# A change to a kernel

A Trainium2 kernel in Tile for eight cores. Each change is traced through the code before it is run; then its result is given, and at the end why.

## The inputs

From the reference program:

~~~python
kernel_name = 'mk_conv_attn_hybrid_d2_conv_nchw256_r2_5fb6e2'
~~~

The reference program's inputs, by name, type and shape, before any split over the cores:

~~~text
x: bfloat16 [8, 128, 32, 32]
L0_conv_bn_gamma: bfloat16 [128]
L0_conv_bn_beta: bfloat16 [128]
L0_conv_bn_mean: bfloat16 [128]
L0_conv_bn_var: bfloat16 [128]
L0_conv_dw_w: bfloat16 [128]
L0_conv_pw_w: bfloat16 [384, 128]
L0_conv_out_w: bfloat16 [128, 128]
L0_conv_out_b: bfloat16 [128]
L1_attn_w_qkv: bfloat16 [384, 128]
L1_attn_w_proj: bfloat16 [128, 128]
L1_attn_qn_w: bfloat16 [2]
L1_attn_kn_w: bfloat16 [2]
L1_ffn_Wr: bfloat16 [128, 8]
L1_ffn_br: bfloat16 [8]
L1_ffn_W1: bfloat16 [8, 128, 128]
L1_ffn_b1: bfloat16 [8, 128]
L1_ffn_g1: bfloat16 [8, 128]
L1_ffn_be1: bfloat16 [8, 128]
L1_ffn_m1: bfloat16 [8, 128]
L1_ffn_v1: bfloat16 [8, 128]
L1_ffn_W2: bfloat16 [8, 128, 128]
L1_ffn_b2: bfloat16 [8, 128]
L1_ffn_g2: bfloat16 [8, 128]
L1_ffn_be2: bfloat16 [8, 128]
L1_ffn_m2: bfloat16 [8, 128]
L1_ffn_v2: bfloat16 [8, 128]
L1_ffn_Wo: bfloat16 [8, 128, 128]
L1_ffn_bo: bfloat16 [8, 128]
~~~

## The kernel

This version passes the check below.

~~~python
from contextlib import ExitStack
import ml_dtypes
import numpy as np
from concourse import mybir
F32 = mybir.dt.float32
BF = mybir.dt.bfloat16
ALU = mybir.AluOpType
ACTF = mybir.ActivationFunctionType
AX = mybir.AxisListType
NB = 8
EARLY = 3
LANES = 5
DMAFROM = 2
GROUPS = [list(range(8))]
RING = (3, 2)
MB = 3
SAFE = 60.0
GUARD = 2
def input_shard_spec():
    return {"x": (("core_a", "core_b", "hbm"), None, None, None)}
def _consts():
    p = np.arange(128)
    ident = np.eye(128)
    qmask = ((p[:, None] % 32) // 2 == np.arange(16)[None, :]) * 1.0
    onehot = (p[:, None] // 32 == np.arange(4)[None, :]) * 1.0
    j = np.arange(64)
    m1 = (64 + j[None, :] >= p[:, None]) * 1.0
    m0 = (j[None, :] >= (p[:, None] % 64)) * 1.0
    a = np.concatenate([ident, qmask, onehot, m0, m1], axis=1)
    kt = np.arange(8)
    sel = ((p % 32)[:, None, None] == 4 * kt[None, :, None] + (p // 32)[None, None, :]) * 1.0
    pk = np.where((p >= 32) & (p < 40), p - 32, p)
    sel8 = np.broadcast_to((pk[:, None, None] == kt[None, :, None]), (128, 8, 128)) * 1.0
    return (
        a.astype(ml_dtypes.bfloat16),
        sel.reshape(128, 1024).astype(ml_dtypes.bfloat16),
        sel8.reshape(128, 1024).astype(ml_dtypes.bfloat16),
        sel8[:8].reshape(8, 1024).astype(np.float32),
    )
def kernel(tc, ins, outs):
    nc = tc.nc
    V, S, PE, G = nc.vector, nc.scalar, nc.tensor, nc.gpsimd
    ca, csel, csel8, csel8f = _consts()
    d_ca = nc.inline_tensor(ca, name="k_ca")
    d_sel = nc.inline_tensor(csel, name="k_sel")
    d_sel8 = nc.inline_tensor(csel8, name="k_sel8")
    d_sel8f = nc.inline_tensor(csel8f, name="k_sel8f")
    d_cm = nc.inline_tensor(np.triu(np.full((128, 128), -1e30), 1).astype(ml_dtypes.bfloat16), name="k_cm")
    d_r = [nc.dram_tensor("r_bounce%d" % i, [4, 32, 128], BF) for i in range(NB)]
    x = ins["x"]
    out = outs[0].rearrange("b c h w -> c b (h w)")
    with (
        tc.sbuf_pool(name="const", bufs=1) as cp,
        tc.sbuf_pool(name="work", bufs=2) as wp,
        tc.psum_pool(name="misc", bufs=1) as mp,
        ExitStack() as fast,
    ):
        turn = [0]
        slow = [False]
        e0p = fast.enter_context(tc.sbuf_pool(name="e0", bufs=6))
        ep = fast.enter_context(tc.sbuf_pool(name="eoff", bufs=5))
        sp = fast.enter_context(tc.psum_pool(name="sring", bufs=1))
        op = fast.enter_context(tc.psum_pool(name="opool", bufs=1))
        def scap():
            return RING[turn[0] % len(RING)]
        def sbank():
            n, i = scap(), turn[0] % len(RING)
            turn[0] += 1
            return sp.tile([128, n, 512], F32, tag="S%d" % i, name="S"), n
        lane = ["f"]
        def misc(shape, dt=F32):
            return mp.tile(shape, dt, tag="m" + lane[0], name="m")
        x_sb = cp.tile([128, 1024], BF, name="x_sb")
        bnp = cp.tile([128, 5], BF, name="bnp")
        pw_ld = cp.tile([128, 3, 128], BF, name="pw_ld")
        c_a = cp.tile([128, ca.shape[1]], BF, name="c_a")
        bn = [ins["L0_conv_bn_" + k].rearrange("(p o) -> p o", o=1) for k in ("var", "gamma", "beta", "mean")]
        bn.append(ins["L0_conv_dw_w"].rearrange("(p o) -> p o", o=1))
        S.dma_start(out=x_sb[:], in_=x.rearrange("b c h w -> (b c) (h w)"))
        nc.sync.dma_start(out=bnp[:, 0:1], in_=bn[0])
        G.dma_start(out=bnp[:, 1:2], in_=bn[1])
        nc.sync.dma_start(out=pw_ld[:], in_=ins["L0_conv_pw_w"].rearrange("(a p) c -> p a c", p=128))
        S.dma_start(out=bnp[:, 4:5], in_=bn[4])
        G.dma_start(out=bnp[:, 2:3], in_=bn[2])
        nc.sync.dma_start(out=c_a[:], in_=d_ca[:, :])
        S.dma_start(out=bnp[:, 3:4], in_=bn[3])
        sel = cp.tile([128, 8, 128], BF, name="sel")
        G.dma_start(out=sel[:], in_=d_sel[:, :].rearrange("p (a b) -> p a b", a=8))
        wo_ld = cp.tile([128, 2, 128], BF, name="wo_ld")
        nc.sync.dma_start(out=wo_ld[:, 0, :], in_=ins["L0_conv_out_w"][:, :])
        nc.sync.dma_start(out=wo_ld[:, 1, :], in_=ins["L1_attn_w_proj"][:, :])
        pads = cp.tile([128, 128], BF, name="pads")
        V.memset(pads[:], 0.0)
        nc.sync.dma_start(out=pads[0:1, :], in_=ins["L0_conv_out_b"].rearrange("(o p) -> o p", o=1))
        wq_ld = cp.tile([128, 3, 128], BF, name="wq_ld")
        nc.sync.dma_start(out=wq_ld[:], in_=ins["L1_attn_w_qkv"].rearrange("(a p) c -> p a c", p=128))
        sel8 = cp.tile([128, 8, 128], BF, name="sel8")
        nc.sync.dma_start(out=sel8[:], in_=d_sel8[:, :].rearrange("p (a b) -> p a b", a=8))
        qkw = cp.tile([128, 2, 2], BF, name="qkw")
        for i, k in enumerate(("qn", "kn")):
            nc.sync.dma_start(out=qkw[:, i, :], in_=ins[f"L1_attn_{k}_w"][:].partition_broadcast(128))
        wr = cp.tile([128, 8], BF, name="wr")
        nc.sync.dma_start(out=wr[:], in_=ins["L1_ffn_Wr"][:, :])
        brb = cp.tile([128, 8], BF, name="brb")
        nc.sync.dma_start(out=brb[:], in_=ins["L1_ffn_br"][:].partition_broadcast(128))
        bop = cp.tile([128, 128], BF, name="bop")
        V.memset(bop[:], 0.0)
        nc.sync.dma_start(out=bop[0:8, :], in_=ins["L1_ffn_bo"][:, :])
        sel8f = cp.tile([8, 8, 128], F32, name="sel8f")
        nc.sync.dma_start(out=sel8f[:], in_=d_sel8f[:, :].rearrange("p (a b) -> p a b", a=8))
        p8 = cp.tile([8, 10, 128], BF, name="p8")
        for i, k in enumerate(("v1", "v2", "g1", "g2", "b1", "b2", "m1", "m2", "be1", "be2")):
            nc.sync.dma_start(out=p8[:, i, :], in_=ins["L1_ffn_" + k][:, :])
        wl = []
        for k in ("W1", "W2", "Wo"):
            w = cp.tile([128, 8, 128], BF, name="ld_" + k)
            nc.sync.dma_start(out=w[:], in_=ins["L1_ffn_" + k].rearrange("e d h -> d e h"))
            wl.append(w)
        W1l, W2l, Wo = wl
        ident = c_a[:, 0:128]
        qmask = c_a[:, 128:144]
        onehot = c_a[:, 144:148]
        m0 = c_a[:, 148:212]
        m1 = c_a[:, 212:276]
        Kt = cp.tile([128, 1024], BF, name="Kt")
        V6o = cp.tile([128, 8, 64, 6], BF, name="V6o")
        V6d = [cp.tile([128, 4, 16, 6], BF, name=f"V6d{i}") for i in range(4)]
        T = cp.tile([128, 8, 128], F32, name="T")
        wTp = [cp.tile([128, 128], BF, name=f"wTp{i}") for i in range(2)]
        G.memset(V6o[:], 1.0)
        for i in range(4):
            G.memset(V6d[i][:], 0.0)
            G.memset(V6d[i][0:64, :, 0:8, 2:3], 1.0)
            G.memset(V6d[i][64:128, :, 8:16, 2:3], 1.0)
            G.memset(V6d[i][:, :, :, 5:6], 1.0)
        for i in range(2):
            G.memset(wTp[i][:], 0.0)
        eps5 = cp.tile([128, 1], F32, name="eps5")
        V.memset(eps5[:], 1e-5)
        eps6 = cp.tile([128, 1], F32, name="eps6")
        V.memset(eps6[:], 1e-6)
        eps3 = cp.tile([128, 1], F32, name="eps3")
        V.memset(eps3[:], 1e-3)
        S.preload_act_table_set("natural_log_exp_and_others")
        def rsqrt(out_ap, in_ap, eps, shape, scale=1.0):
            n = in_ap.shape[0]
            tmp = wp.tile(shape, F32, tag="rs%d%s" % (shape[1], lane[0]), name="rs")
            S.activation(tmp[0:n], in_ap, ACTF.Ln, bias=eps[0:n], scale=scale)
            S.activation(out_ap, tmp[0:n], ACTF.Exp, scale=-0.5)
        bnf = cp.tile([128, 8], F32, name="bnf")
        rsqrt(bnf[:, 0:1], bnp[:, 0:1], eps5, [128, 1])
        V.tensor_tensor(bnf[:, 1:2], bnp[:, 1:2], bnp[:, 4:5], ALU.mult)
        V.tensor_tensor(bnf[:, 2:3], bnf[:, 0:1], bnf[:, 1:2], ALU.mult)
        V.tensor_tensor(bnf[:, 3:4], bnp[:, 3:4], bnf[:, 2:3], ALU.mult)
        V.tensor_tensor(bnf[:, 4:5], bnp[:, 2:3], bnp[:, 4:5], ALU.mult)
        V.tensor_tensor(bnf[:, 5:6], bnf[:, 4:5], bnf[:, 3:4], ALU.subtract)
        xn = cp.tile([128, 1024], BF, name="xn")
        V.tensor_scalar(xn[:], x_sb[:], bnf[:, 2:3], bnf[:, 5:6], ALU.mult, ALU.add)
        pwT = cp.tile([128, 4, 3, 32], BF, name="pwT")
        tp = misc([128, 3, 128], BF)
        for a in range(3):
            PE.transpose(tp[:, a, :], pw_ld[:, a, :], ident)
        V.tensor_copy(pwT[:].rearrange("p n k c -> p (n k c)"), tp[:].rearrange("p a c -> p (a c)"))
        Q0 = cp.tile([128, 1024], BF, name="Q0")
        K0 = cp.tile([128, 1024], BF, name="K0")
        V0 = cp.tile([128, 8, 128], BF, name="V0")
        pw3 = cp.tile([128, 3, 128], BF, name="pw3")
        for kind in range(3):
            V.tensor_copy(pw3[:, kind, :].rearrange("p (n c) -> p n c", n=4), pwT[:, :, kind, :])
        for kind, dst in ((1, K0), (0, Q0)):
            ps, _ = sbank()
            for h in range(2):
                PE.matmul(ps[:, h, :], lhsT=pw3[:, kind, :], rhs=xn[:, 512 * h : 512 * h + 512], start=True, stop=True)
            (S.copy if kind == 1 else V.tensor_copy)(dst[:].rearrange("p (a b) -> p a b", a=2), ps[:, 0:2, :])
        ps, _ = sbank()
        for t in range(8):
            PE.matmul(ps[:, t // 4, 128 * (t % 4) : 128 * (t % 4) + 128], lhsT=xn[:, 128 * t : 128 * t + 128], rhs=pw3[:, 2, :], start=True, stop=True)
        S.copy(V0[:].rearrange("p (a b) c -> p a (b c)", a=2), ps[:, 0:2, :])
        wqkvT = cp.tile([128, 384], BF, name="wqkvT")
        woT = cp.tile([128, 2, 128], BF, name="woT")
        def late_weights():
            tp = misc([128, 2, 128], BF)
            for a in range(2):
                PE.transpose(tp[:, a, :], wo_ld[:, a, :], ident)
            S.copy(woT[:], tp[:])
            tp = misc([128, 3, 128], BF)
            for a in range(3):
                PE.transpose(tp[:, a, :], wq_ld[:, a, :], ident)
            S.copy(wqkvT[:], tp[:].rearrange("p a c -> p (a c)"))
        prod = cp.tile([128, 2], F32, name="qkprod")
        qmw = cp.tile([128, 16], F32, name="qmw")
        zero = cp.tile([128, 384], BF, name="zero")
        V.memset(zero[:], 0.0)
        def make_qmw():
            V.tensor_tensor(prod[:], qkw[:, 0, :], qkw[:, 1, :], ALU.mult)
            par = cp.tile([128, 2], F32, name="par")
            V.tensor_reduce(par[:], ident.rearrange("p (a d) -> p d a", d=2), AX.X, ALU.add)
            V.tensor_tensor(par[:], par[:], prod[:], ALU.mult)
            col = cp.tile([128, 1], F32, name="qcol")
            V.tensor_reduce(col[:], par[:], AX.X, ALU.add)
            V.tensor_scalar(qmw[:], qmask, col[:], float(1.0 / np.sqrt(2.0)), ALU.mult, ALU.mult)
            G.tensor_copy(qmx[:], qmw[:, :, None].to_broadcast([128, 16, 128]))
        qmx = cp.tile([128, 16, 128], BF, name="qmx")
        shc = cp.tile([128, 2, 8], F32, name="shc")
        def fold_ffn():
            sc = cp.tile([8, 2, 128], F32, name="ffsc")
            sh = cp.tile([8, 2, 128], BF, name="ffsh")
            tmp = cp.tile([8, 2, 128], F32, name="fftmp")
            rsqrt(sc[:].rearrange("p a b -> p (a b)"), p8[:, 0:2, :].rearrange("p a b -> p (a b)"), eps3, [8, 256])
            V.tensor_tensor(sc[:], sc[:], p8[:, 2:4, :], ALU.mult)
            V.tensor_tensor(tmp[:], p8[:, 4:6, :], p8[:, 6:8, :], ALU.subtract)
            V.tensor_tensor(tmp[:], tmp[:], sc[:], ALU.mult)
            V.tensor_tensor(tmp[:], tmp[:], p8[:, 8:10, :], ALU.add)
            yield
            for l, (Wl, Ws) in enumerate(((W1l, W1l), (W2l, W2l))):
                for hf in range(2):
                    yield
                    ps = misc([128, 4, 128])
                    for e in range(4):
                        PE.matmul(ps[:, e, :], lhsT=sel8f[:, 4 * hf + e, :], rhs=sc[:, l, :], start=True, stop=True)
                    V.tensor_tensor(Ws[:, 4 * hf : 4 * hf + 4, :], Wl[:, 4 * hf : 4 * hf + 4, :], ps[:], ALU.mult)
            ps = misc([128, 2, 8])
            for l in range(2):
                PE.matmul(ps[:, l, :], lhsT=tmp[:, l, :], rhs=sel8f[:, :, 0], start=True, stop=True)
            V.tensor_copy(shc[:], ps[:])
        INV = float(1.0 / np.sqrt(32.0))
        units0 = [(n, h) for h in range(2) for n in range(4)]
        E0s = {}
        def cpy(b):
            return S.copy if b < EARLY else V.tensor_copy
        def qk0(b, lo, cnt):
            q = slice(128 * b, 128 * b + 128)
            ps, _ = sbank()
            us = units0[lo : lo + cnt]
            for i in range(4):
                for u, (n, h) in enumerate(us):
                    r = slice(32 * n, 32 * n + 32)
                    kt = 4 * h + i
                    PE.matmul(ps[:, u, 128 * i : 128 * i + 128], lhsT=K0[r, 128 * kt : 128 * kt + 128], rhs=Q0[r, q], start=True, stop=True)
            return ps
        def exp0(b, lo, cnt, ps):
            if lo == 0:
                E0s[b] = e0p.tile([128, 8, 512], BF, tag="E0", name="E0")
            S.activation(E0s[b][:, lo : lo + cnt, :], ps[:, 0:cnt, :], ACTF.Exp, scale=INV)
        def L0(b, both):
            E0 = E0s[b]
            D = misc([128, 128])
            for u, (n, h) in enumerate(units0):
                for i in range(4):
                    kt = 4 * h + i
                    PE.matmul(D[:, 32 * n + 4 * kt : 32 * n + 4 * kt + 4], lhsT=E0[:, u, 128 * i : 128 * i + 128], rhs=onehot, start=True, stop=True)
            yield
            R = wp.tile([128, 128], BF, tag="R", name="R")
            with nc.allow_low_precision(reason="softmax weights are bf16"):
                V.reciprocal(R[:], D[:])
            yield
            tp = misc([128, 128], BF)
            PE.transpose(tp[:], R[:], ident)
            RT = wp.tile([128, 128], BF, tag="RT", name="RT")
            cpy(b)(RT[:], tp[:])
            yield
            if b < DMAFROM or slow[0]:
                for u, (n, h) in enumerate(units0):
                    if both:
                        lane[0] = "fm"[u % 2]
                    ps = misc([128, 512])
                    r = slice(32 * n, 32 * n + 32)
                    for i in range(4):
                        PE.matmul(ps[:, 128 * i : 128 * i + 128], lhsT=sel[r, 4 * h + i, :], rhs=RT[r, :], start=True, stop=True)
                    V.tensor_tensor(E0[:, u, :], E0[:, u, :], ps[:], ALU.mult)
                    if not both or u % 2:
                        yield
            else:
                nc.sync.dma_start(out=d_r[b].rearrange("y k q -> k y q"), in_=RT[:])
                RB = e0p.tile([128, 4, 8, 128], BF, tag="RB", name="RB", bufs=1)
                for yy in range(4):
                    nc.sync.dma_start(
                        out=RB[32 * yy : 32 * yy + 32].rearrange("p n k q -> p (n k q)"),
                        in_=d_r[b][yy].rearrange("k q -> (k q)").partition_broadcast(32),
                    )
                yield 0 if b == 2 else 8
                for h in range(2):
                    E4 = E0[:, 4 * h : 4 * h + 4, :].rearrange("p n (i q) -> p n i q", i=4)
                    V.tensor_tensor(E4, E4, RB[:, :, 4 * h : 4 * h + 4, :], ALU.mult)
                yield
            O = misc([128, 4, 32])
            for n in range(4):
                for kt in range(8):
                    PE.matmul(
                        O[:, n, :], lhsT=E0[:, 4 * (kt // 4) + n, 128 * (kt % 4) : 128 * (kt % 4) + 128], rhs=V0[:, kt, 32 * n : 32 * n + 32],
                        start=(kt == 0), stop=(kt == 7),
                    )
            Os = wp.tile([128, 128], BF, tag="Os", name="Os")
            cpy(b)(Os[:], O[:].rearrange("p n c -> p (n c)"))
            yield
            tp = misc([128, 128], BF)
            PE.transpose(tp[:], Os[:], ident)
            OTs = wp.tile([128, 128], BF, tag="OTs", name="OTs")
            cpy(b)(OTs[:], tp[:])
            yield
            return OTs
        def layernorm(src, dst, tag):
            st = wp.tile([128, 6], F32, tag="st" + tag, name="st")
            mv = wp.tile([128, 2], F32, tag="mv" + tag, name="mv")
            V.bn_stats(st[:], src)
            V.bn_aggr(mv[:], st[:])
            rstd = wp.tile([128, 1], F32, tag="rstd" + tag, name="rstd")
            rsqrt(rstd[:], mv[:, 1:2], eps5, [128, 1])
            if dst is not None:
                V.tensor_copy(dst, src)
                src = dst
            y = wp.tile([128, 128], BF, tag=tag, name="lny")
            V.tensor_scalar(y[:], src, mv[:, 0:1], rstd[:], ALU.subtract, ALU.mult)
            yield
            tp = misc([128, 128], BF)
            PE.transpose(tp[:], y[:], ident)
            yT = wp.tile([128, 128], BF, tag=tag + "T", name="lnyT")
            V.tensor_copy(yT[:], tp[:])
            yield
            return yT
        Qms, sts = {}, {}
        def prep(b, OTs):
            q = slice(128 * b, 128 * b + 128)
            t = misc([128, 128])
            PE.matmul(t[:], lhsT=x_sb[:, q], rhs=ident, start=True, stop=False)
            PE.matmul(t[:], lhsT=sel8[:, 0, :], rhs=pads[:], start=False, stop=False)
            PE.matmul(t[:], lhsT=OTs[:], rhs=woT[:, 0, :], start=False, stop=True)
            yT = yield from layernorm(t[:], T[:, b, :], "ln1")
            qkv = misc([128, 512])
            PE.matmul(qkv[:, 0:384], lhsT=yT[:], rhs=wqkvT[:], start=True, stop=True)
            ydup = wp.tile([128, 2, 64], BF, tag="ydup", name="ydup")
            G.tensor_copy(ydup[:], yT[:, None, 0:64].to_broadcast([128, 2, 64]))
            PE.matmul(qkv[:, 384:512], lhsT=ydup[:].rearrange("p a b -> p (a b)"), rhs=wqkvT[:, 256:384], start=True, stop=True)
            yield
            qk3 = qkv[:, 0:256].rearrange("p (h d) -> p h d", d=2)
            sq = wp.tile([128, 128, 2], F32, tag="sq", name="sq")
            qks = wp.tile([128, 256], F32, tag="qks", name="qks")
            V.tensor_copy(qks[:], qkv[:, 0:256])
            qk3 = qks[:].rearrange("p (h d) -> p h d", d=2)
            vv = wp.tile([128, 2, 128], BF, tag="vv", name="vv")
            cpy(b)(vv[:], qkv[:, 256:512].rearrange("p (a b) -> p a b", a=2))
            V.tensor_tensor(sq[:], qk3, qk3, ALU.mult)
            ss = wp.tile([128, 128], F32, tag="ss", name="ss")
            V.tensor_tensor(ss[:], sq[:, :, 0], sq[:, :, 1], ALU.add)
            rr = wp.tile([128, 128], F32, tag="rr", name="rr")
            rsqrt(rr[:], ss[:], eps6, [128, 128], scale=0.5)
            yield
            v4 = vv[:, 0, :].rearrange("p (h d) -> p h d", d=2)
            vd = V6d[b % 4]
            v5 = vv[:, 0, :].rearrange("p (g s d) -> p g s d", g=4, d=2)
            v6 = vv[:, 1, :].rearrange("p (g s d) -> p g s d", g=4, d=2)
            G.tensor_copy(vd[0:64, :, 0:8, 0:2], v5[0:64, :, 0:8, :])
            G.tensor_copy(vd[64:128, :, 8:16, 0:2], v6[64:128, :, 8:16, :])
            G.tensor_copy(vd[:].rearrange("p g s c -> p (g s) c")[:, :, 3:5], v4)
            G.tensor_copy(V6o[:, b, :, 0:2], v4)
            G.tensor_copy(V6o[:, b, :, 3:5], v4)
            qkn = wp.tile([128, 256], BF, tag="qkn", name="qkn")
            V.tensor_tensor(
                qkn[:].rearrange("p (h d) -> p h d", d=2), qk3, rr[:, :, None].to_broadcast([128, 128, 2]), ALU.mult
            )
            yield
            tp = misc([128, 2, 128], BF)
            PE.transpose(tp[:, 0, :], qkn[:, 0:128], ident)
            PE.transpose(tp[:, 1, :], qkn[:, 128:256], ident)
            qT = wp.tile([128, 128], BF, tag="qT", name="qT")
            V.tensor_copy(qT[:], tp[:, 0, :])
            cpy(b)(Kt[:, q], tp[:, 1, :])
            Qm = wp.tile([128, 16, 128], BF, tag="Qm", name="Qm", bufs=4)
            V.tensor_tensor(Qm[:], qT[:, None, :].to_broadcast([128, 16, 128]), qmx[:], ALU.mult)
            Qms[b] = Qm
            yield
        def front(b, both=False):
            OTs = yield from L0(b, both)
            yield from prep(b, OTs)
        ctx = {}
        def groups():
            for b in range(NB):
                a0, a1 = list(range(4)), list(range(8))
                off = [(kt, j, g) for kt in range(b) for j in range(4) for g in range(4)]
                seq = []
                cap = yield ("begin", b, None)
                while b == 1 and off:
                    us, off = off[:cap], off[cap:]
                    cap = yield ("off", b, us)
                while a0 or a1:
                    if cap == 2 and a0 or not a1:
                        us, a0 = a0[:2], a0[2:]
                        kind = "a0"
                    else:
                        us, a1 = a1[:cap], a1[cap:]
                        kind = "a1"
                    cap = yield (kind, b, us)
                while off:
                    us, off = off[:cap], off[cap:]
                    cap = yield ("off", b, us)
        def qk(kind, b, us):
            kd = 128 * b
            Qm = Qms[b]
            ps, _ = sbank()
            for i, u in enumerate(us):
                if kind == "a0":
                    r = slice(32 * u, 32 * u + 32)
                    for half in range(2):
                        PE.matmul(
                            ps[64 * half : 64 * half + 64, i, :], lhsT=Kt[r, kd : kd + 64],
                            rhs=Qm[r, 8 * half : 8 * half + 8, 0:64], start=True, stop=True,
                            tile_position=(32 * u, 64 * half), skip_group_check=True,
                        )
                elif kind == "a1":
                    g, jj = u % 4, u // 4
                    r = slice(32 * g, 32 * g + 32)
                    PE.matmul(ps[:, i, :], lhsT=Kt[r, kd : kd + 128], rhs=Qm[r, 8 * jj : 8 * jj + 8, 64:128], start=True, stop=True)
                else:
                    kt, j, g = u
                    r = slice(32 * g, 32 * g + 32)
                    PE.matmul(ps[:, i, :], lhsT=Kt[r, 128 * kt : 128 * kt + 128], rhs=Qm[r, 4 * j : 4 * j + 4, :], start=True, stop=True)
            return ps
        def begin(b):
            ctx[b] = [None, None, 0]
        def exps(kind, b, us, ps):
            n = len(us)
            if kind != "off" and ctx[b][1] is None:
                ctx[b][1] = wp.tile([128, 2, 4, 8, 128], BF, tag="Ed", name="Ed", bufs=1)
            Ed = ctx[b][1]
            if kind == "a0":
                Ea = wp.tile([128, 2, 512], BF, tag="Ea", name="Ea")
                S.activation(Ea[:, 0:n, :], ps[:, 0:n, :], ACTF.Exp)
                with tc.high_priority(offset=2000):
                    for jj in range(2):
                        V.tensor_tensor(
                            Ed[:, jj, us[0] : us[0] + n, :, 0:64].rearrange("p g s q -> p (g s) q"),
                            Ea[:, 0:n, :].rearrange("p g (s q) -> p (g s) q", q=64),
                            m0[:, None, :].to_broadcast([128, 8 * n, 64]), ALU.mult,
                        )
                return None
            if kind == "a1":
                eu = Ed[:].rearrange("p j g s q -> p (j g) s q")
                dst = eu[:, us[0] : us[0] + n, :, 64:128].rearrange("p u s q -> p (u s) q")
                S.activation(dst, ps[:, 0:n, :].rearrange("p u (s q) -> p (u s) q", q=64), ACTF.Exp)
                with tc.high_priority(offset=2000):
                    V.tensor_tensor(dst, dst, m1[:, None, :].to_broadcast([128, 8 * n, 64]), ALU.mult)
                return None
            E = ep.tile([128, 3, 512], BF, tag="E", name="E")
            S.activation(E[:, 0:n, :], ps[:, 0:n, :], ACTF.Exp)
            return E
        def zero_o(b):
            o = op.tile([128, 64, 6], F32, tag="o", name="o")
            PE.matmul(o[:].rearrange("p h c -> p (h c)"), lhsT=zero[:, 0:128], rhs=zero[:], start=True, stop=False, skip_group_check=True)
            ctx[b][0] = o
        def pvs(kind, b, us, E):
            o, Ed, _ = ctx[b]
            if kind != "off":
                ctx[b][2] += len(us)
                if ctx[b][2] == 12:
                    for s in range(16):
                        for g in range(4):
                            h = 16 * g + s
                            PE.matmul(o[:, h, :], lhsT=Ed[:, s // 8, g, s % 8, :], rhs=V6d[b % 4][:, g, s, :], start=False, stop=False, skip_group_check=True)
                return
            for i, (kt, j, g) in enumerate(us):
                for k in range(4):
                    h = 16 * g + 4 * j + k
                    PE.matmul(o[:, h, :], lhsT=E[:, i, 128 * k : 128 * k + 128], rhs=V6o[:, kt, h, :], start=False, stop=False, skip_group_check=True)
        def evac(b):
            o = ctx[b][0]
            osb = wp.tile([128, 64, 3], F32, tag="osb", name="osb", bufs=4)
            V.tensor_copy(osb[0:64], o[0:64, :, 0:3])
            (S.copy if b == NB - 1 else V.tensor_copy)(osb[64:128], o[64:128, :, 3:6])
            return osb
        def last_experts(lT, lga):
            h = [[wp.tile([128, 4, 128], BF, tag="lh%d%d" % (l, i), name="lh", bufs=1) for i in range(2)] for l in range(2)]
            def layer(l):
                for i in range(2):
                    ps, _ = sbank()
                    for e in range(4):
                        ee = 4 * i + e
                        PE.matmul(
                            ps[:, 0, 128 * e : 128 * e + 128], lhsT=(W2l if l else W1l)[:, ee, :],
                            rhs=(h[0][i][:, e, :] if l else lT[:]), start=True, stop=True,
                        )
                    yield ps
            def act(l, i, ps):
                for e in range(4):
                    ee = 4 * i + e
                    z = ps[:, 0, 128 * e : 128 * e + 128]
                    if i == 0:
                        V.tensor_scalar(h[l][i][:, e, :], z, shc[:, l, ee : ee + 1], 0.0, ALU.add, ALU.max)
                    else:
                        S.activation(h[l][i][:, e, :], z, ACTF.Relu, bias=shc[:, l, ee : ee + 1])
            p1 = list(layer(0))
            act(0, 0, p1[0])
            act(0, 1, p1[1])
            gs = wp.tile([128, 8], F32, tag="gs", name="gs")
            V.tensor_reduce(gs[:], lga[:].rearrange("p r e -> p e r"), AX.X, ALU.add)
            V.scalar_tensor_tensor(gs[:], gs[:], 0.125, brb[:], ALU.mult, ALU.add)
            gm = wp.tile([128, 4], F32, tag="gm", name="gm")
            V.tensor_reduce(gm[:, 0:1], gs[:], AX.X, ALU.max, negate=True)
            ge = wp.tile([128, 8], F32, tag="ge", name="ge")
            S.activation(ge[:], gs[:], ACTF.Exp, bias=gm[:, 0:1])
            p2 = list(layer(1))
            V.tensor_reduce(gm[:, 1:2], ge[:], AX.X, ALU.add)
            V.reciprocal(gm[:, 2:3], gm[:, 1:2])
            gw = wp.tile([128, 8], BF, tag="gw", name="gw")
            V.tensor_scalar(gw[:], ge[:], gm[:, 2:3], None, ALU.mult)
            lane[0] = "f"
            tp = misc([128, 128], BF)
            PE.transpose(tp[0:8, :], gw[:], ident)
            wT = wTp[(NB - 1) % 2]
            V.tensor_copy(wT[0:8, :], tp[0:8, :])
            act(1, 0, p2[0])
            act(1, 1, p2[1])
            for i in range(2):
                lane[0] = "mf"[i]
                pw = misc([128, 4, 128])
                for e in range(4):
                    PE.matmul(pw[:, e, :], lhsT=sel8[:, 4 * i + e, :], rhs=wT[:], start=True, stop=True)
                V.tensor_tensor(h[1][i][:], h[1][i][:], pw[:], ALU.mult)
            return wT, h[1]
        def mid(b, osb):
            rc = wp.tile([128, 64], F32, tag="rc", name="rc")
            V.reciprocal(rc[:], osb[:, :, 2])
            y = wp.tile([128, 64, 2], BF, tag="y", name="y")
            V.tensor_tensor(y[:], osb[:, :, 0:2], rc[:, :, None].to_broadcast([128, 64, 2]), ALU.mult)
            yield
            tp = misc([128, 128], BF)
            PE.transpose(tp[:], y[:].rearrange("p h d -> p (h d)"), ident)
            yT = wp.tile([128, 128], BF, tag="yT", name="yT")
            V.tensor_copy(yT[:], tp[:])
            pr = misc([128, 128])
            PE.matmul(pr[:], lhsT=yT[:], rhs=woT[:, 1, :], start=True, stop=True)
            V.tensor_tensor(T[:, b, :], T[:, b, :], pr[:], ALU.add)
            yield
            t2b = wp.tile([128, 128], BF, tag="t2b", name="t2b", bufs=3)
            G.tensor_copy(t2b[:], T[:, b, :])
            lT = yield from layernorm(T[:, b, :], None, "ln2")
            lg = misc([128, 8])
            PE.matmul(lg[:], lhsT=lT[:], rhs=wr[:], start=True, stop=True)
            carry = b == GUARD and not slow[0]
            ne = 9 if carry else 8
            lgs = wp.tile([128, ne], F32, tag="lgs%d" % ne, name="lgs", bufs=1 if carry else 2)
            V.tensor_copy(lgs[:, 0:8], lg[:])
            if carry:
                V.tensor_copy(lgs[:, 8:9], okc[:, 4:5])
            lga = wp.tile([128, 8, ne], F32, tag="lga%d" % ne, name="lga", bufs=1 if carry else 2)
            with tc.collective(replica_groups=GROUPS, shared_outs=[lga[:]], sems=1, stream="lg") as cc:
                inc = cc.remote_dma_broadcast_einops(lga[:], lgs[:], remote_sem=cc.sems[0], repeat="R p f -> S p R f")
                cc.wait_inc(cc.sems[0], inc, acquire=[lga[:]])
            yield
            if b == NB - 1 and not slow[0]:
                with tc.manual_schedule(engines={mybir.EngineType.PE, mybir.EngineType.DVE, mybir.EngineType.Activation}):
                    wT, h2 = last_experts(lT, lga)
            else:
                h1 = wp.tile([128, 8, 128], BF, tag="h1", name="h1", bufs=1)
                h2 = wp.tile([128, 8, 128], BF, tag="h2", name="h2", bufs=1)
                for l, (Ws, src, dst) in enumerate(((W1l, None, h1), (W2l, h1, h2))):
                    for hf in range(2):
                        ps = misc([128, 4, 128])
                        for e in range(4):
                            ee = 4 * hf + e
                            PE.matmul(ps[:, e, :], lhsT=Ws[:, ee, :], rhs=(lT[:] if src is None else src[:, ee, :]), start=True, stop=True)
                        for e in range(4):
                            ee = 4 * hf + e
                            V.tensor_scalar(dst[:, ee, :], ps[:, e, :], shc[:, l, ee : ee + 1], 0.0, ALU.add, ALU.max)
                        yield
                gs = wp.tile([128, 8], F32, tag="gs", name="gs")
                V.tensor_reduce(gs[:], lga[:, :, 0:8].rearrange("p r e -> p e r"), AX.X, ALU.add)
                if carry:
                    okm = cp.tile([128, 2], F32, name="okm")
                    V.tensor_reduce(okm[:, 0:1], lga[:, :, 8], AX.X, ALU.min)
                    V.tensor_scalar(okm[:, 1:2], okm[:, 0:1], -1.0, 1.0, ALU.mult, ALU.add)
                    V.tensor_copy(badi[:], okm[:, 1:2])
                V.scalar_tensor_tensor(gs[:], gs[:], 0.125, brb[:], ALU.mult, ALU.add)
                gm = wp.tile([128, 4], F32, tag="gm", name="gm")
                V.tensor_reduce(gm[:, 0:1], gs[:], AX.X, ALU.max, negate=True)
                ge = wp.tile([128, 8], F32, tag="ge", name="ge")
                S.activation(ge[:], gs[:], ACTF.Exp, bias=gm[:, 0:1])
                yield
                V.tensor_reduce(gm[:, 1:2], ge[:], AX.X, ALU.add)
                V.reciprocal(gm[:, 2:3], gm[:, 1:2])
                gw = wp.tile([128, 8], BF, tag="gw", name="gw")
                V.tensor_scalar(gw[:], ge[:], gm[:, 2:3], None, ALU.mult)
                tp = misc([128, 128], BF)
                PE.transpose(tp[0:8, :], gw[:], ident)
                wT = wTp[b % 2]
                V.tensor_copy(wT[0:8, :], tp[0:8, :])
                yield
                for hf in range(2):
                    ps = misc([128, 4, 128])
                    for e in range(4):
                        PE.matmul(ps[:, e, :], lhsT=sel8[:, 4 * hf + e, :], rhs=wT[:], start=True, stop=True)
                    V.tensor_tensor(h2[:, 4 * hf : 4 * hf + 4, :], h2[:, 4 * hf : 4 * hf + 4, :], ps[:], ALU.mult)
                    yield
            ps = misc([128, 128])
            PE.matmul(ps[:], lhsT=t2b[:], rhs=ident, start=True, stop=False)
            PE.matmul(ps[:], lhsT=bop[:], rhs=wT[:], start=False, stop=False)
            for e in range(8):
                PE.matmul(ps[:], lhsT=Wo[:, e, :], rhs=(h2[e // 4][:, e % 4, :] if b == NB - 1 and not slow[0] else h2[:, e, :]), start=False, stop=(e == 7))
            fin = wp.tile([128, 128], BF, tag="fin", name="fin")
            V.tensor_copy(fin[:], ps[:])
            fa = wp.tile([128, 8, 128], BF, tag="fa", name="fa")
            with tc.collective(replica_groups=GROUPS, shared_outs=[fa[:]], sems=1, stream="fin") as cc:
                inc = cc.remote_dma_broadcast_einops(fa[:], fin[:], remote_sem=cc.sems[0], repeat="R p f -> S p R f")
                cc.wait_inc(cc.sems[0], inc, acquire=[fa[:]])
            nc.sync.dma_start(out=out[:, :, 128 * b : 128 * b + 128], in_=fa[:])
            yield
        okc = cp.tile([128, 8], F32, name="okc")
        badi = cp.tile([128, 1], mybir.dt.int32, name="badi")
        def bounds():
            am = wp.tile([128, 3], F32, tag="am", name="am", bufs=1)
            V.tensor_reduce(am[:, 0:1], Q0[:], AX.X, ALU.max, apply_absolute_value=True)
            yield
            V.tensor_reduce(am[:, 1:2], K0[:], AX.X, ALU.max, apply_absolute_value=True)
            V.tensor_tensor(am[:, 2:3], am[:, 0:1], am[:, 1:2], ALU.mult)
            av = wp.tile([128, 128], BF, tag="av", name="av", bufs=1)
            V.tensor_copy(av[:], am[:, 2:3].to_broadcast([128, 128]))
            ps = misc([128, 4])
            PE.matmul(ps[:], lhsT=av[:], rhs=onehot, start=True, stop=True)
            V.tensor_scalar(okc[:, 0:4], ps[:], INV, SAFE, ALU.mult, ALU.is_le)
            V.tensor_reduce(okc[:, 7:8], prod[:], AX.X, ALU.max, apply_absolute_value=True)
            V.tensor_scalar(okc[:, 5:6], okc[:, 7:8], float(np.sqrt(2.0)), SAFE, ALU.mult, ALU.is_le)
            V.tensor_reduce(okc[:, 6:7], okc[:, 0:4], AX.X, ALU.min)
            V.tensor_tensor(okc[:, 4:5], okc[:, 6:7], okc[:, 5:6], ALU.min)
            yield
        def safe_path(zp, zs, zo):
            cm = zp.tile([128, 128], BF, tag="cm", name="cm", bufs=1)
            nc.sync.dma_start(out=cm[:], in_=d_cm[:, :])
            def scores0(b):
                q = slice(128 * b, 128 * b + 128)
                mx = zp.tile([128, 4, 2, 16], BF, tag="mx", name="mx")
                for lo in range(0, 8, 3):
                    ps = zs.tile([128, 3, 512], F32, tag="zs", name="zs")
                    for i, (n, h) in enumerate(units0[lo : lo + 3]):
                        r = slice(32 * n, 32 * n + 32)
                        PE.matmul(ps[:, i, :], lhsT=Q0[r, q], rhs=K0[r, 512 * h : 512 * h + 512], start=True, stop=True)
                    for i, (n, h) in enumerate(units0[lo : lo + 3]):
                        V.tensor_reduce(mx[:, n, h, :], ps[:, i, :].rearrange("p (y x) -> p y x", x=32), AX.X, ALU.max)
                tp = misc([128, 128], BF)
                PE.transpose(tp[:], mx[:].rearrange("p n h y -> p (n h y)"), ident)
                mT = zp.tile([128, 128], BF, tag="mT", name="mT")
                V.tensor_scalar(mT[:], tp[:], -1.0, None, ALU.mult)
                E0s[b] = E0 = zp.tile([128, 8, 512], BF, tag="zE0", name="zE0")
                for lo in range(0, 8, 3):
                    ps = zs.tile([128, 3, 512], F32, tag="zs", name="zs")
                    us = units0[lo : lo + 3]
                    for i in range(4):
                        for u, (n, h) in enumerate(us):
                            r = slice(32 * n, 32 * n + 32)
                            kt = 4 * h + i
                            o = ps[:, u, 128 * i : 128 * i + 128]
                            PE.matmul(o, lhsT=K0[r, 128 * kt : 128 * kt + 128], rhs=Q0[r, q], start=True, stop=False, skip_group_check=True)
                            PE.matmul(o, lhsT=sel[r, kt, :], rhs=mT[r, :], start=False, stop=True, skip_group_check=True)
                    S.activation(E0[:, lo : lo + len(us), :], ps[:, 0 : len(us), :], ACTF.Exp, scale=INV)
            def attend(b):
                nk = 128 * b + 128
                Qm = Qms[b]
                o = zo.tile([128, 64, 3], F32, tag="zo", name="zo")
                for h in range(64):
                    g, j = h // 16, h % 16
                    r = slice(32 * g, 32 * g + 32)
                    ps = zs.tile([128, 3, 512], F32, tag="zs", name="zs")
                    sc = ps[:].rearrange("p a k -> p (a k)")
                    for c in range(0, nk, 512):
                        e = min(nk, c + 512)
                        PE.matmul(sc[:, c:e], lhsT=Qm[r, j, :], rhs=Kt[r, c:e], start=True, stop=True)
                    V.tensor_tensor(sc[:, nk - 128 : nk], sc[:, nk - 128 : nk], cm[:], ALU.add)
                    nm = zp.tile([128, 1], F32, tag="nm", name="nm")
                    V.tensor_reduce(nm[:], sc[:, 0:nk], AX.X, ALU.max, negate=True)
                    P = zp.tile([128, 1024], BF, tag="zP", name="zP")
                    S.activation(P[:, 0:nk], sc[:, 0:nk], ACTF.Exp, bias=nm[:])
                    tp = zo.tile([128, 8, 128], BF, tag="zt", name="zt")
                    for kt in range(b + 1):
                        PE.transpose(tp[:, kt, :], P[:, 128 * kt : 128 * kt + 128], ident)
                    PT = zp.tile([128, 8, 128], BF, tag="zPT", name="zPT")
                    V.tensor_copy(PT[:, 0 : b + 1, :], tp[:, 0 : b + 1, :])
                    for kt in range(b + 1):
                        PE.matmul(o[:, h, :], lhsT=PT[:, kt, :], rhs=V6o[:, kt, h, 0:3], start=(kt == 0), stop=(kt == b))
                osb = wp.tile([128, 64, 3], F32, tag="osb", name="osb", bufs=4)
                V.tensor_copy(osb[:], o[:])
                return osb
            for b in range(NB):
                lane[0] = "f"
                scores0(b)
                for _ in front(b, False):
                    pass
                osb = attend(b)
                lane[0] = "m"
                for _ in mid(b, osb):
                    pass
        gi = [0]
        fq = {}
        mq = []
        cur = [0]
        def adv(it):
            it[1] = max(1, it[1] - 1)
            try:
                next(it[0])
                return True
            except StopIteration:
                return False
        def adv_f(b):
            lane[0] = "fm"[b % 2] if b < LANES else "f"
            it = fq[b]
            it[1] = max(1, it[1] - 1)
            try:
                it[2] = gi[0] + (next(it[0]) or 0)
            except StopIteration:
                del fq[b]
        def run_f(b):
            while b in fq:
                adv_f(b)
        def step_m():
            lane[0] = "m"
            if mq and not adv(mq[0]):
                mq.pop(0)
            return bool(mq)
        def run_m():
            while step_m():
                pass
        def step_f():
            for b in sorted(fq)[: 2 if min(fq, default=NB) < 4 else 1]:
                if gi[0] >= fq[b][2]:
                    adv_f(b)
        FS, MS = 14, 16
        mq.append([fold_ffn(), 6, "fold"])
        mq.append([bounds(), 2, "bounds"])
        l0q = [b for b in range(NB)]
        def l0_exps(b):
            lo = 0
            while lo < 8:
                cnt = min(scap(), 8 - lo)
                with tc.high_priority(offset=4000):
                    ps = qk0(b, lo, cnt)
                exp0(b, lo, cnt, ps)
                lo += cnt
            fq[b] = [front(b, b == 0), FS, 0]
            l0q.remove(b)
        l0_exps(0)
        late_weights()
        l0_exps(1)
        make_qmw()
        for b in (0, 1, 0, 1, 0, 1, 0, 0, 0, 0):
            adv_f(b)
        while 0 in fq or 1 in fq:
            for b in (0, 1):
                if b in fq:
                    adv_f(b)
        for b in range(2, 6):
            l0_exps(b)
            if b == 2:
                for _ in range(4):
                    adv_f(2)
        stream = groups()
        pend = []
        hist = []
        total = {b: 5 + (16 * b * 2 + 4) // 5 for b in range(NB)}
        left = [sum(total.values())]
        started, over = [False], [False]
        l0_wait, gap = [], [0]
        def fill():
            while not over[0] and len(pend) < 2:
                if l0_wait and gap[0] >= 1:
                    gap[0] = 0
                    b, lo = l0_wait[0]
                    cnt = min(scap(), 8 - lo)
                    with tc.high_priority(offset=4000):
                        ps = qk0(b, lo, cnt)
                    pend.append(("L0", b, (lo, cnt), ps))
                    l0_wait[0][1] += cnt
                    if l0_wait[0][1] >= 8:
                        l0_wait.pop(0)
                    continue
                gap[0] += 1
                try:
                    kind, b, us = stream.send(scap()) if started[0] else next(stream)
                    started[0] = True
                    if kind == "begin":
                        run_f(b)
                        begin(b)
                        if b + 6 < NB:
                            l0_wait.append([b + 6, 0])
                        continue
                except StopIteration:
                    over[0] = True
                    break
                with tc.high_priority(offset=4000):
                    ps = qk(kind, b, us)
                pend.append((kind, b, us, ps))
        def flush(hist):
            for k2, b2, us2, E2 in hist:
                if ctx[b2][0] is None:
                    if b2 > 0:
                        finish(b2 - 1)
                    zero_o(b2)
                pvs(k2, b2, us2, E2)
        def finish(b):
            with tc.high_priority(offset=4000):
                osb = evac(b)
            mq.append([mid(b, osb), MS, "m%d" % b])
        fill()
        seen = -1
        bad = []
        while pend:
            kind, b, us, ps = pend.pop(0)
            if kind == "L0":
                exp0(b, us[0], us[1], ps)
                if us[0] + us[1] == 8:
                    fq[b] = [front(b, b == 0), FS, 0]
                fill()
                continue
            if b != seen:
                seen, bleft = b, total[b]
                if b == NB - 1:
                    while any(it[2] == "m%d" % GUARD for it in mq):
                        step_m()
                    bad.append(nc.values_load(badi[0:1, 0:1], min_val=0, max_val=1))
            cur[0] = b
            E = exps(kind, b, us, ps)
            fill()
            flush(hist)
            hist = [(kind, b, us, E)]
            urgent = sum(it[1] for k, it in fq.items() if k <= b + 2)
            todo = sum(it[1] for it in mq) + MS * max(0, 6 - b)
            n = -(-urgent * 4 // (3 * max(1, bleft)))
            if b <= 2:
                n = max(n, 4)
            m = max(1, -(-todo // max(1, left[0] - 4)))
            bleft -= 1
            gi[0] += 1
            left[0] -= 1
            for _ in range(n):
                step_f()
            for _ in range(m if b >= 2 else 0):
                step_m()
        flush(hist)
        finish(NB - 1)
        run_m()
        fast.close()
        slow[0] = True
        with tc.If(bad[0] > 0):
            with (
                tc.sbuf_pool(name="zsb", bufs=2) as zp,
                tc.psum_pool(name="zsc", bufs=1) as zs,
                tc.psum_pool(name="zout", bufs=1) as zo,
            ):
                safe_path(zp, zs, zo)
~~~

## The check

Each version is built for the chip and then run in the instruction-level simulator with its race detector on. The run must end, and the outputs must be finite and agree with the reference within bounds. A version can fail by a data race, a semaphore race, a deadlock, NaN or inf, wrong values, a read of memory that it has not written, or a refusal by the build. The simulator fills memory that was never written with NaN and refuses most reads of bytes that still belong to an earlier tile. Tile gives a tile its slot at its first write; tiles of one tag take their slots in the order in which the code first writes them, while other ready work may be reordered; a deadlock over slots is found when the kernel is built. The race detector takes semaphore waits and drains, with what follows from them, as order. Queue order serves between TensorE's matmuls and transposes, except in the row-tile case below; on another engine it does not order a compute instruction's write after an earlier compute instruction's read, whatever the distance. It also counts as data races, when nothing orders them, two engines on one PSUM bank and 32-partition quadrant, reads included; two matmuls from different row tiles of one tiling mode into one bank and quadrant; and two Pool instructions in which different Q7 cores both read or both write the same 16 partitions, the cores being counted from each operand's start partition. A wait on an engine's compute instruction covers its earlier compute instructions. Most reads of SBUF or PSUM bytes last written under another tensor's name are refused, padding included.

## Change 1, to the kernel above

~~~diff
--- before.py
+++ after.py
@@ -231,12 +231,11 @@
         def qk0(b, lo, cnt):
             q = slice(128 * b, 128 * b + 128)
             ps, _ = sbank()
-            us = units0[lo : lo + cnt]
-            for i in range(4):
-                for u, (n, h) in enumerate(us):
+            for u in range(cnt):
+                kt = lo + u
+                for n in range(4):
                     r = slice(32 * n, 32 * n + 32)
-                    kt = 4 * h + i
-                    PE.matmul(ps[:, u, 128 * i : 128 * i + 128], lhsT=K0[r, 128 * kt : 128 * kt + 128], rhs=Q0[r, q], start=True, stop=True)
+                    PE.matmul(ps[:, u, 128 * n : 128 * n + 128], lhsT=K0[r, 128 * kt : 128 * kt + 128], rhs=Q0[r, q], start=True, stop=True)
             return ps
         def exp0(b, lo, cnt, ps):
             if lo == 0:
@@ -245,10 +244,9 @@
         def L0(b, both):
             E0 = E0s[b]
             D = misc([128, 128])
-            for u, (n, h) in enumerate(units0):
-                for i in range(4):
-                    kt = 4 * h + i
-                    PE.matmul(D[:, 32 * n + 4 * kt : 32 * n + 4 * kt + 4], lhsT=E0[:, u, 128 * i : 128 * i + 128], rhs=onehot, start=True, stop=True)
+            for kt in range(8):
+                for n in range(4):
+                    PE.matmul(D[:, 32 * n + 4 * kt : 32 * n + 4 * kt + 4], lhsT=E0[:, kt, 128 * n : 128 * n + 128], rhs=onehot, start=True, stop=True)
             yield
             R = wp.tile([128, 128], BF, tag="R", name="R")
             with nc.allow_low_precision(reason="softmax weights are bf16"):
@@ -260,15 +258,15 @@
             cpy(b)(RT[:], tp[:])
             yield
             if b < DMAFROM or slow[0]:
-                for u, (n, h) in enumerate(units0):
+                for kt in range(8):
                     if both:
-                        lane[0] = "fm"[u % 2]
+                        lane[0] = "fm"[kt % 2]
                     ps = misc([128, 512])
-                    r = slice(32 * n, 32 * n + 32)
-                    for i in range(4):
-                        PE.matmul(ps[:, 128 * i : 128 * i + 128], lhsT=sel[r, 4 * h + i, :], rhs=RT[r, :], start=True, stop=True)
-                    V.tensor_tensor(E0[:, u, :], E0[:, u, :], ps[:], ALU.mult)
-                    if not both or u % 2:
+                    for n in range(4):
+                        r = slice(32 * n, 32 * n + 32)
+                        PE.matmul(ps[:, 128 * n : 128 * n + 128], lhsT=sel[r, kt, :], rhs=RT[r, :], start=True, stop=True)
+                    V.tensor_tensor(E0[:, kt, :], E0[:, kt, :], ps[:], ALU.mult)
+                    if not both or kt % 2:
                         yield
             else:
                 nc.sync.dma_start(out=d_r[b].rearrange("y k q -> k y q"), in_=RT[:])
@@ -280,14 +278,14 @@
                     )
                 yield 0 if b == 2 else 8
                 for h in range(2):
-                    E4 = E0[:, 4 * h : 4 * h + 4, :].rearrange("p n (i q) -> p n i q", i=4)
+                    E4 = E0[:, 4 * h : 4 * h + 4, :].rearrange("p i (n q) -> p n i q", n=4)
                     V.tensor_tensor(E4, E4, RB[:, :, 4 * h : 4 * h + 4, :], ALU.mult)
                 yield
             O = misc([128, 4, 32])
             for n in range(4):
                 for kt in range(8):
                     PE.matmul(
-                        O[:, n, :], lhsT=E0[:, 4 * (kt // 4) + n, 128 * (kt % 4) : 128 * (kt % 4) + 128], rhs=V0[:, kt, 32 * n : 32 * n + 32],
+                        O[:, n, :], lhsT=E0[:, kt, 128 * n : 128 * n + 128], rhs=V0[:, kt, 32 * n : 32 * n + 32],
                         start=(kt == 0), stop=(kt == 7),
                     )
             Os = wp.tile([128, 128], BF, tag="Os", name="Os")
@@ -641,15 +639,15 @@
                 E0s[b] = E0 = zp.tile([128, 8, 512], BF, tag="zE0", name="zE0")
                 for lo in range(0, 8, 3):
                     ps = zs.tile([128, 3, 512], F32, tag="zs", name="zs")
-                    us = units0[lo : lo + 3]
-                    for i in range(4):
-                        for u, (n, h) in enumerate(us):
+                    cnt = min(3, 8 - lo)
+                    for u in range(cnt):
+                        kt = lo + u
+                        for n in range(4):
                             r = slice(32 * n, 32 * n + 32)
-                            kt = 4 * h + i
-                            o = ps[:, u, 128 * i : 128 * i + 128]
+                            o = ps[:, u, 128 * n : 128 * n + 128]
                             PE.matmul(o, lhsT=K0[r, 128 * kt : 128 * kt + 128], rhs=Q0[r, q], start=True, stop=False, skip_group_check=True)
                             PE.matmul(o, lhsT=sel[r, kt, :], rhs=mT[r, :], start=False, stop=True, skip_group_check=True)
-                    S.activation(E0[:, lo : lo + len(us), :], ps[:, 0 : len(us), :], ACTF.Exp, scale=INV)
+                    S.activation(E0[:, lo : lo + cnt, :], ps[:, 0:cnt, :], ACTF.Exp, scale=INV)
             def attend(b):
                 nk = 128 * b + 128
                 Qm = Qms[b]
~~~

### Trace

1. The hunks in order.
 - `qk0`: the ring tile `ps` from `sbank()` (tags S0, S1; 3 or 2 banks) changes meaning. Bank `u` held one unit `(n, h)` with four key tiles; it now holds one key tile `kt = lo + u` with four heads `n`.
 - `L0`, the sums: reads of `E0` become `E0[:, kt, 128 * n : ...]`; the columns of `D` keep their formula.
 - `L0`, the broadcast branch for `b < DMAFROM or slow[0]`: one `misc([128, 512])` bank per `kt`, with `n` inside.
 - `L0`, the DMA branch: the `E4` rearrange becomes `"p i (n q) -> p n i q"`.
 - `L0`, the product `O`: `lhsT=E0[:, kt, 128 * n : 128 * n + 128]`.
 - `safe_path.scores0`: the second loop over `zs` gets the new layout, with `cnt` in place of `len(us)`.
 No semaphore, pool, tag or tile shape changes.

2. Layout of `E0`: do writer and readers agree? `qk0` with `lo=0, cnt=3` writes banks 0, 1, 2 for kt 0, 1, 2, and columns 128n hold head n. `exp0` copies `ps[:, 0:cnt, :]` into `E0s[b][:, lo : lo + cnt, :]`, so `E0[:, kt, 128n + q]` is head n, key tile kt, query q. For b=0 the ring gives 3, 2, 3: lo = 0, 3, 5, and 5+3 = 8, so kt ends at 7. A start on the 2-bank slot gives 2, 3, 2, then min(3, 1) = 1, which ends at kt 7 as well. The coverage is whole.

3. Reader `D`: column `32 * n + 4 * kt` receives `E0[:, kt, 128n..]` times `onehot`. The first trip is n=0, kt=0, column 0; the last is n=3, kt=7, columns 124 to 127. The previous code put the same (n, kt) there. `lhsT` spans all 128 partitions, so every matmul into `D` uses all rows, and there is only one row position. Queue order on TensorE serves here.

4. The DMA branch: `E0[:, 4h:4h+4, :]` has i = kt - 4h and 512 = (n q). The view p n i q has strides 128, 512, 1 over n, i, q and shape [128, 4, 4, 128]. `RB[:, :, 4h:4h+4, :]` is p n k q with the same shape, so the indices match. The operands are bf16 in SBUF on VectorE, with three free dimensions, as before. The input and the output are the same view, so there is no shifted overlap. This closes on values and shapes.

5. Reader `O`: head n, key tile kt, with `V0[:, kt, 32n..]`. The contraction is over 128 key rows, and each n is a group started at kt=0 and finished at kt=7 before the next n starts. A later start clears the bits of the bank, but the earlier group is complete by then. Values agree.

6. Now the PSUM side of `qk0`. The lines are `for u in range(cnt):`, `for n in range(4):`, `r = slice(32 * n, 32 * n + 32)`, and `PE.matmul(ps[:, u, 128 * n : 128 * n + 128], lhsT=K0[r, ...], rhs=Q0[r, q], start=True, stop=True)`. The operands start at partitions 0, 32, 64 and 96 and contract over 32 rows each, so the row tiles are (0), (32), (64), (96). The output is all 128 partitions of bank `u`, with 512 bytes for each n: bytes 0 to 511, 512 to 1023, 1024 to 1535 and 1536 to 2047. The last dimension of `ps` is 512 fp32 = 2048 bytes, exactly one bank. Four row tiles therefore write one bank across all four quadrants.

7. Could these four be ordered? The first two for b=0, lo=0, u=0 are n=0 from rows 0 to 31 into columns 0 to 127 of bank 0, and n=1 from rows 32 to 63 into columns 128 to 255 of that same bank. Nothing stands between them: no read by another engine, no wait, no new tile. The columns are disjoint, but the Trainium skill on PSUM says that two TensorE writes from different row tiles of one tiling mode into one bank and quadrant collide at 4 or more fp32 columns; here there are 128. The page on TensorE says that matmuls of different row groups overlap, starting about 4 ns apart. Matmuls of distinct row tiles finishing in issue order does not keep them from writing at once.

8. Does Tile order such pairs? Two TensorE instructions get queue order only, and the pair across row tiles is the named exception. `skip_group_check` and `tc.high_priority(offset=4000)` add no dependency between the four. The check's wording also lists this pair as a data race.

9. Did the replaced code hold the same pattern? There, bank `u` belonged to one `(n, h)`, so `r` was fixed within a bank and only i moved along its columns. Neighbouring instructions changed row tile, but they changed bank along with it: u=0 with n=0, u=1 with n=1, u=2 with n=2. The property that kept the banks apart is what the reordering of axes removes. Reuse of a ring slot by a later call is separated by the `S.activation` in `exp0`.

10. Broadcast branch: for `kt`, `ps = misc([128, 512])` is one bank, and the loop over n writes `ps[:, 128n..]` from `sel[r, kt, :]` and `RT[r, :]`, with r at 0, 32, 64, 96. This is the same conflict, in b=0 and b=1. The previous version held r fixed per `ps`. It comes after the `qk0` instance, since `l0_exps(0)` is issued first.

11. `scores0`: for each n a `start=True` matmul and a `start=False` matmul with `sel[r, kt, :]` and `mT[r, :]` go into bank u, followed by the next n with another row tile. The conflict is the same, and there a start from the next row tile may also touch the bits between a pair. This path lies under `tc.If(bad[0] > 0)`, so it matters only if the guard trips.

12. Might a build refusal come first? Every operand starts at 0, 32, 64 or 96, outputs are 128 fp32 columns in one bank, and no name is left undefined: `units0` still serves `scores0`'s first loop, and `cnt` is a parameter of `qk0` and is set in `scores0`. No space grows. Nothing there stops a build.

13. Weighing. Index relabelling is consistent in every reader, so wrong values, NaN and unwritten reads have no source besides the conflict. The conflict in `qk0` is met on the first trip and on every schedule, because nothing orders n=0 against n=1 in one bank. The second, in the broadcast branch, follows; the third is conditional. The forecast is a data race reported between matmuls of different row tiles in one PSUM bank and quadrant, first in the `S` tile of `qk0`.

Verdict before the run: it fails with a data race (chance of passing: 3 in 100).

### Result

The version failed with a data race.

~~~text
concourse.bass_interp.WorkerRaceCondition: Worker process crashed during simulation: 1 (exit code 1), 2 (exit code 1), 3 (exit code 1), 4 (exit code 1), 5 (exit code 1), 6 (exit code 1), 7 (exit code 1), 8 (exit code 1)
Worker 1 raised bass_rust.PsumBankConflict: PSUM bank conflict (core 0): PE WRITE(S_255) and the earlier PE WRITE(S_255) both use PSUM bank 5, partitions 0-31, and nothing orders them: the earlier instruction is PE instruction #44 and engine PE is only synchronized with PE instructions through #20. PSUM collision: two Tensor Engine matmuls from different row tiles (stationary operands at SBUF partitions 0 and 32, tiling mode 32x128) write the same PSUM bank quadrant (partitions 0-127 and 0-127) without ordering. The PE array runs different row tiles of one tiling mode concurrently; on trn2 thi [cut]
Prior Instruction I-256 :  PE Matmult wait:S[DVE_88]>=18 out=[dt.float32@S_255_set:[[1024, 128], [1, 128]]] in=[dt.bfloat16@Q0_220_set:[[1024, 32], [1, 128]], dt.bfloat16@K0_221_set:[[1024, 32], [1, 128]]] start_tensor_calc=True stop_tensor_calc=True tile_size=(32, 128) tile_position=(0, 0) ldweights=False  layer=timed_kernel
Current Instruction I-257 :  PE Matmult out=[dt.float32@S_255_set+128:[[1024, 128], [1, 128]]] in=[dt.bfloat16@Q0_220_set+32768:[[1024, 32], [1, 128]], dt.bfloat16@K0_221_set+32768:[[1024, 32], [1, 128]]] start_tensor_calc=True stop_tensor_calc=True tile_size=(32, 128) tile_position=(32, 0) ldweights=False  layer=timed_kernel
Prior Instruction Traceback:
File "kernel.py", line 735, in kernel
l0_exps(0)
File "kernel.py", line 730, in l0_exps
ps = qk0(b, lo, cnt)
File "kernel.py", line 238, in qk0
PE.matmul(ps[:, u, 128 * n : 128 * n + 128], lhsT=K0[r, 128 * kt : 128 * kt + 128], rhs=Q0[r, q], start=True, stop=True)
Curre
~~~

## Why change 1 failed

Another version passed the same check. Against the failing version (the hunks that bear on the fault; 2 others are left out):

~~~diff
--- before.py
+++ after.py
@@ -231,11 +231,12 @@
         def qk0(b, lo, cnt):
             q = slice(128 * b, 128 * b + 128)
             ps, _ = sbank()
-            for u in range(cnt):
-                kt = lo + u
-                for n in range(4):
+            us = units0[lo : lo + cnt]
+            for i in range(4):
+                for u, (n, h) in enumerate(us):
                     r = slice(32 * n, 32 * n + 32)
-                    PE.matmul(ps[:, u, 128 * n : 128 * n + 128], lhsT=K0[r, 128 * kt : 128 * kt + 128], rhs=Q0[r, q], start=True, stop=True)
+                    kt = 4 * h + i
+                    PE.matmul(ps[:, u, 128 * i : 128 * i + 128], lhsT=K0[r, 128 * kt : 128 * kt + 128], rhs=Q0[r, q], start=True, stop=True)
             return ps
         def exp0(b, lo, cnt, ps):
             if lo == 0:
@@ -258,16 +260,21 @@
             cpy(b)(RT[:], tp[:])
             yield
             if b < DMAFROM or slow[0]:
-                for kt in range(8):
-                    if both:
-                        lane[0] = "fm"[kt % 2]
-                    ps = misc([128, 512])
-                    for n in range(4):
-                        r = slice(32 * n, 32 * n + 32)
-                        PE.matmul(ps[:, 128 * n : 128 * n + 128], lhsT=sel[r, kt, :], rhs=RT[r, :], start=True, stop=True)
-                    V.tensor_tensor(E0[:, kt, :], E0[:, kt, :], ps[:], ALU.mult)
-                    if not both or kt % 2:
-                        yield
+                step = 2 if both else 1
+                for lo in range(0, 8, step):
+                    us = units0[lo : lo + step]
+                    pss = []
+                    for k in range(step):
+                        if both:
+                            lane[0] = "fm"[k]
+                        pss.append(misc([128, 512]))
+                    for i in range(4):
+                        for ps, (n, h) in zip(pss, us):
+                            r = slice(32 * n, 32 * n + 32)
+                            PE.matmul(ps[:, 128 * i : 128 * i + 128], lhsT=sel[r, 4 * h + i, :], rhs=RT[r, :], start=True, stop=True)
+                    for k, ps in enumerate(pss):
+                        V.tensor_tensor(E0[:, lo + k, :], E0[:, lo + k, :], ps[:], ALU.mult)
+                    yield
             else:
                 nc.sync.dma_start(out=d_r[b].rearrange("y k q -> k y q"), in_=RT[:])
                 RB = e0p.tile([128, 4, 8, 128], BF, tag="RB", name="RB", bufs=1)
@@ -639,15 +646,15 @@
                 E0s[b] = E0 = zp.tile([128, 8, 512], BF, tag="zE0", name="zE0")
                 for lo in range(0, 8, 3):
                     ps = zs.tile([128, 3, 512], F32, tag="zs", name="zs")
-                    cnt = min(3, 8 - lo)
-                    for u in range(cnt):
-                        kt = lo + u
-                        for n in range(4):
+                    us = units0[lo : lo + 3]
+                    for i in range(4):
+                        for u, (n, h) in enumerate(us):
                             r = slice(32 * n, 32 * n + 32)
-                            o = ps[:, u, 128 * n : 128 * n + 128]
+                            kt = 4 * h + i
+                            o = ps[:, u, 128 * i : 128 * i + 128]
                             PE.matmul(o, lhsT=K0[r, 128 * kt : 128 * kt + 128], rhs=Q0[r, q], start=True, stop=False, skip_group_check=True)
                             PE.matmul(o, lhsT=sel[r, kt, :], rhs=mT[r, :], start=False, stop=True, skip_group_check=True)
-                    S.activation(E0[:, lo : lo + cnt, :], ps[:, 0:cnt, :], ACTF.Exp, scale=INV)
+                    S.activation(E0[:, lo : lo + len(us), :], ps[:, 0 : len(us), :], ACTF.Exp, scale=INV)
             def attend(b):
                 nk = 128 * b + 128
                 Qm = Qms[b]
~~~

After the change, `qk0` loops `for n in range(4):` inside one bank `u` and writes `ps[:, u, 128 * n : 128 * n + 128]` with operands on `r = slice(32 * n, 32 * n + 32)`. Four 32-row tiles thus write four column blocks of the same 2 KiB bank, over all 128 partitions.

The message names the first pair. I-256 (`tile_position=(0, 0)`) writes `S_255_set`. I-257 (`tile_position=(32, 0)`) writes `S_255_set+128`. Both are in PSUM bank 5, in the first `qk0` of `l0_exps(0)`. No wait separates them.

The rule is in the message, the check text and the Trainium skill's PSUM page: queue order between TensorE instructions does not cover different row tiles of one mode writing one bank and quadrant. Disjoint columns do not help.

In hunk 1 the repair restores `for u, (n, h) in enumerate(us):` with `128 * i`. A bank then belongs to one unit, hence one row tile. The hunk in `L0` gives each unit its own `misc([128, 512])`, and the hunk in `scores0` gives each unit its own bank. This cures the fault; it does not merely silence the check.

The kernel would go wrong on a chip too. The PSUM page reports error 1004 for such writes at 4 or more fp32 columns, and here each matmul has 128.

The trace in hindsight. The cause was right. Steps 6 to 8 decided it: one bank, four row tiles, queue order insufficient.

One sentence of step 2 is false: "For b=0 the ring gives 3, 2, 3: lo = 0, 3, 5". K0, Q0 and V0 already took three `sbank()` turns, so turn 3 has cap 2. The counts are 2, 3, 2, 1 with lo = 0, 2, 5, 7. The message's partition step of 1024 confirms a two-bank tile. The verdict does not depend on it, since `u=0` is written first either way.

Step 9's "u=2 with n=2" does not occur in that first call, which has only u = 0 and 1.

The result settles the `qk0` pair alone. The second and third places (steps 10 and 11) were not run to a report; the passing version has neither. Step 10's "in b=0 and b=1" is incomplete: by `or slow[0]` the same branch serves every `b` on the safe path.

To carry over. When a change reorders what shares a PSUM bank, list the SBUF start partition of the operands for every matmul into each bank: different row tiles of one tiling mode must not meet in one bank and quadrant unordered, even at disjoint columns.
